# PSUM bank for the group-variance matmul in the normalisation prologue of a three-direction conv-GRU kernel with hand-placed semaphores

A Trainium2 kernel in raw Bass, reviewed for correctness before it was run.

## The reference

~~~python
import numpy as np
import jax
import jax.numpy as jnp
def _softmax(x, axis=-1):
    return jax.nn.softmax(x, axis=axis)
def _gelu(x):
    return jax.nn.gelu(x, approximate=True)
def _silu(x):
    return jax.nn.silu(x)
def _sigmoid(x):
    return jax.nn.sigmoid(x)
def _layernorm(x, axis=-1, eps=1e-05):
    m = jnp.mean(x, axis=axis, keepdims=True)
    v = jnp.var(x, axis=axis, keepdims=True)
    return (x - m) / jnp.sqrt(v + eps)
def _scatter_add(tgt, idx, src, axis=0):
    return tgt.at[idx].add(src)
def _segment_sum(src, seg, n):
    return jax.ops.segment_sum(src, seg, n)
kernel_name = 'mk_conv_preact_d1_conv_nchw256_r2_446599'
def setup_inputs(seed: int=0):
    np.random.seed(seed)
    _w = jnp.asarray
    def _rec_inputs():
        import jax
        import jax.numpy as jnp
        _gk = jax.random.key(seed)
        x = 7.22e-05 + 1 * jax.random.normal(jax.random.fold_in(_gk, 1), (8, 128, 32, 32), jnp.float32)
        return x
    x = _rec_inputs()
    def _L0_conv_setup():
        import jax, jax.numpy as jnp
        import numpy as np
        from jax import lax
        B, C, H, W = (8, 128, 32, 32)
        def _conv1d(x, w, b):
            y = lax.conv_general_dilated(x, w, (1,), ((1, 1),), dimension_numbers=('NCH', 'OIH', 'NCH'))
            return y + b[None, :, None]
        def _gru_step(x, h, wih, whh):
            gi = x @ wih.T
            gh = h @ whh.T
            ir, iz, i_n = jnp.split(gi, 3, axis=-1)
            hr, hz, h_n = jnp.split(gh, 3, axis=-1)
            r = jax.nn.sigmoid(ir + hr)
            z = jax.nn.sigmoid(iz + hz)
            n = jnp.tanh(i_n + r * h_n)
            return (1.0 - z) * n + z * h
        def _direction(xs, wih, whh, cw, cb):
            T, b, c, L = xs.shape
            def step(h, xr):
                xi = xr.transpose(0, 2, 1).reshape(b * L, c)
                out = _gru_step(xi, h, wih, whh)
                ctx = out.reshape(b, L, c).transpose(0, 2, 1)
                h_new = jnp.tanh(_conv1d(ctx, cw, cb)).transpose(0, 2, 1).reshape(b * L, c)
                return (h_new, ctx)
            h0 = jnp.zeros((b * L, c), xs.dtype)
            _, ctxs = lax.scan(step, h0, xs)
            return ctxs
        key = jax.random.key(seed)
        ks = jax.random.split(key, 20)
        s = 1.0 / np.sqrt(C)
        d = {'x': jax.random.normal(ks[0], (B, C, H, W), jnp.float32)}
        names = ['d', 'u', 'l', 'r']
        for i, nm in enumerate(names):
            d[f'wih_{nm}'] = jax.random.normal(ks[1 + 4 * i], (3 * C, C), jnp.float32) * s
            d[f'whh_{nm}'] = jax.random.normal(ks[2 + 4 * i], (3 * C, C), jnp.float32) * s
            d[f'cw_{nm}'] = jax.random.normal(ks[3 + 4 * i], (C, C, 3), jnp.float32) * s
            d[f'cb_{nm}'] = jnp.zeros((C,), jnp.float32)
        d['w_comb'] = jax.random.normal(ks[17], (C, 4 * C), jnp.float32) * (1.0 / np.sqrt(4 * C))
        d['b_comb'] = jnp.zeros((C,), jnp.float32)
        return d
    _L0_conv_all = _L0_conv_setup()
    _L0_conv_in = {k: v for k, v in _L0_conv_all.items() if k in ('wih_d', 'whh_d', 'cw_d', 'cb_d', 'wih_u', 'whh_u', 'cw_u', 'cb_u', 'wih_l', 'whh_l', 'cw_l', 'cb_l', 'wih_r', 'whh_r', 'cw_r', 'cb_r', 'w_comb', 'b_comb')}
    del _L0_conv_all
    return {'x': x, 'L0_conv_wih_d': _L0_conv_in['wih_d'], 'L0_conv_whh_d': _L0_conv_in['whh_d'], 'L0_conv_cw_d': _L0_conv_in['cw_d'], 'L0_conv_cb_d': _L0_conv_in['cb_d'], 'L0_conv_wih_u': _L0_conv_in['wih_u'], 'L0_conv_whh_u': _L0_conv_in['whh_u'], 'L0_conv_cw_u': _L0_conv_in['cw_u'], 'L0_conv_cb_u': _L0_conv_in['cb_u'], 'L0_conv_wih_l': _L0_conv_in['wih_l'], 'L0_conv_whh_l': _L0_conv_in['whh_l'], 'L0_conv_cw_l': _L0_conv_in['cw_l'], 'L0_conv_cb_l': _L0_conv_in['cb_l'], 'L0_conv_wih_r': _L0_conv_in['wih_r'], 'L0_conv_whh_r': _L0_conv_in['whh_r'], 'L0_conv_cw_r': _L0_conv_in['cw_r'], 'L0_conv_cb_r': _L0_conv_in['cb_r'], 'L0_conv_w_comb': _L0_conv_in['w_comb'], 'L0_conv_b_comb': _L0_conv_in['b_comb']}
def reference(x, L0_conv_wih_d, L0_conv_whh_d, L0_conv_cw_d, L0_conv_cb_d, L0_conv_wih_u, L0_conv_whh_u, L0_conv_cw_u, L0_conv_cb_u, L0_conv_wih_l, L0_conv_whh_l, L0_conv_cw_l, L0_conv_cb_l, L0_conv_wih_r, L0_conv_whh_r, L0_conv_cw_r, L0_conv_cb_r, L0_conv_w_comb, L0_conv_b_comb):
    import jax
    import jax.numpy as jnp
    def _L0_conv_ref(x, wih_d, whh_d, cw_d, cb_d, wih_u, whh_u, cw_u, cb_u, wih_l, whh_l, cw_l, cb_l, wih_r, whh_r, cw_r, cb_r, w_comb, b_comb):
        import jax, jax.numpy as jnp
        import numpy as np
        from jax import lax
        B, C, H, W = (8, 128, 32, 32)
        def _conv1d(x, w, b):
            y = lax.conv_general_dilated(x, w, (1,), ((1, 1),), dimension_numbers=('NCH', 'OIH', 'NCH'))
            return y + b[None, :, None]
        def _gru_step(x, h, wih, whh):
            gi = x @ wih.T
            gh = h @ whh.T
            ir, iz, i_n = jnp.split(gi, 3, axis=-1)
            hr, hz, h_n = jnp.split(gh, 3, axis=-1)
            r = jax.nn.sigmoid(ir + hr)
            z = jax.nn.sigmoid(iz + hz)
            n = jnp.tanh(i_n + r * h_n)
            return (1.0 - z) * n + z * h
        def _direction(xs, wih, whh, cw, cb):
            T, b, c, L = xs.shape
            def step(h, xr):
                xi = xr.transpose(0, 2, 1).reshape(b * L, c)
                out = _gru_step(xi, h, wih, whh)
                ctx = out.reshape(b, L, c).transpose(0, 2, 1)
                h_new = jnp.tanh(_conv1d(ctx, cw, cb)).transpose(0, 2, 1).reshape(b * L, c)
                return (h_new, ctx)
            h0 = jnp.zeros((b * L, c), xs.dtype)
            _, ctxs = lax.scan(step, h0, xs)
            return ctxs
        b, c, h, w = x.shape
        xs_h = x.transpose(2, 0, 1, 3)
        ctx_above = _direction(xs_h, wih_d, whh_d, cw_d, cb_d).transpose(1, 2, 0, 3)
        ctx_below = _direction(xs_h[::-1], wih_u, whh_u, cw_u, cb_u)[::-1].transpose(1, 2, 0, 3)
        xs_w = x.transpose(3, 0, 1, 2)
        _unused_left = _direction(xs_w, wih_l, whh_l, cw_l, cb_l)
        ctx_left = _direction(xs_w[::-1], wih_r, whh_r, cw_r, cb_r)[::-1].transpose(1, 2, 3, 0)
        ctx_right = jnp.zeros_like(ctx_left)
        context_map = jnp.concatenate([ctx_above, ctx_below, ctx_left, ctx_right], axis=1)
        out = jnp.einsum('bchw,oc->bohw', context_map, w_comb) + b_comb[None, :, None, None]
        return out
    def _gn(v, G=32, eps=1e-05):
        B_, C_, H_, W_ = v.shape
        g = v.reshape(B_, G, C_ // G, H_, W_)
        m = jnp.mean(g, axis=(2, 3, 4), keepdims=True)
        s = jnp.var(g, axis=(2, 3, 4), keepdims=True)
        return ((g - m) / jnp.sqrt(s + eps)).reshape(v.shape)
    def _ln_c(v, eps=1e-06):
        m = jnp.mean(v, axis=1, keepdims=True)
        s = jnp.var(v, axis=1, keepdims=True)
        return (v - m) / jnp.sqrt(s + eps)
    def _ln_t(v, eps=1e-05):
        m = jnp.mean(v, axis=-1, keepdims=True)
        s = jnp.var(v, axis=-1, keepdims=True)
        return (v - m) / jnp.sqrt(s + eps)
    def _to_tokens(v):
        B_, C_, H_, W_ = v.shape
        return v.reshape(B_, C_, H_ * W_).transpose(0, 2, 1)
    def _from_tokens(t, like):
        B_, C_, H_, W_ = like.shape
        return t.transpose(0, 2, 1).reshape(B_, C_, H_, W_)
    x = x + _L0_conv_ref(_gn(x), L0_conv_wih_d, L0_conv_whh_d, L0_conv_cw_d, L0_conv_cb_d, L0_conv_wih_u, L0_conv_whh_u, L0_conv_cw_u, L0_conv_cb_u, L0_conv_wih_l, L0_conv_whh_l, L0_conv_cw_l, L0_conv_cb_l, L0_conv_wih_r, L0_conv_whh_r, L0_conv_cw_r, L0_conv_cb_r, L0_conv_w_comb, L0_conv_b_comb)
    return x
_drawn_inputs = setup_inputs
def setup_inputs(seed=0):
    import zlib
    import numpy as np
    out = dict(_drawn_inputs(seed))
    spreads = {'L0_conv_cb_d': (0.0, 0.1),
     'L0_conv_cb_u': (0.0, 0.272),
     'L0_conv_cb_l': (0.0, 0.1),
     'L0_conv_cb_r': (0.0, 0.1),
     'L0_conv_b_comb': (0.0, 0.1)}
    factors = {}
    for name, (base, spread) in spreads.items():
        noise = np.random.default_rng([zlib.crc32(name.encode()), seed]).standard_normal(out[name].shape)
        drawn = base * np.exp(spread * noise) if base else spread * noise
        out[name] = jnp.asarray(drawn.astype(out[name].dtype))
    for name, factor in factors.items():
        out[name] = (out[name] * factor).astype(out[name].dtype)
    return out
~~~

## The kernel before

This version failed with a data race:

~~~text
PsumBankConflict: PSUM bank conflict (core 0): PE WRITE(conv_bank_1) and the earlier DVE READ(conv_bank_1) both use PSUM bank 7, partitions 0-31, and nothing orders them: the earlier instruction is DVE instruction #30 and engine PE is only synchronized with DVE instructions through #29. Two engines may not access one 2048-byte PSUM bank within the same 32-partition quadrant at the same time, reads included and whether or not their bytes overlap (here partitions 0-127 on DVE and 0-127 on PE): the bank is one single-ported RAM per partition and the hardware does not arbitrate. On trn2 the NEFF runs to completion and NRT reports TRAINIUM_NC_ERROR_TYPE_PSUM_COLLISION (NRT_EXEC_COMPLETED_WITH_ERR, code 1004), a colliding read can return corrupted data and a colliding Activation or DVE write is mostly dropped; measured for every pairing of a PE write, an Activation read or write and a DVE read or write in one block, clean across quadrants and across banks. Order the two with a semaphore wait, or put them on different banks. (neuron-cc's scheduler fences such pairs, in a pass concourse does not run; Tile serializes the accesses to each PSUM bank.)
Prior Instruction I-773 : DVE TensorCopy out=[dt.float32@gmean_set:[[8, 128], [1, 8]]] in=[dt.float32@conv_bank_1_set:[[512, 128], [1, 8]]] 
[cut]
~~~

~~~python
import concourse.bass as bass
import concourse.mybir as mybir
B, C, H, W = 8, 128, 32, 32
GROUPS = 32
GROUP_C = C // GROUPS
LINE = W
STEPS = H
COLS = B * LINE
PAD = LINE + 2
SPACE = H * W
DIRS = 3
GATES = 3
TAPS = 3
DIR_BLOCKS = 2 * GATES + TAPS
BLOCKS = DIRS + DIRS * DIR_BLOCKS
SETS = 2 * DIRS + 1
EPS = 1e-5
ACT_SCALE = 512.0
W_TOP = 2.0 ** 14
LEAST_SUM = 2.0 ** -100
HI, LO = 0, 1
COMB = DIRS
OUT_COLS = 512
CHUNK_ROWS = OUT_COLS // W
CHUNKS_B = SPACE // OUT_COLS
RING = 4
COMB_SET = SETS - 1
ACT_IMAGES = (2, 5)
ACT_NORMED = (5, 6, 7)
SET_GROUPS = ((0, 2), (2, SETS))
UNROLLED = 11
FRONT_WARM, CHAIN_WARM, LAST_WARM = 12, 4, 6
class Cells:
    def __init__(self, rows, cols=(0, W)):
        self.rows, self.cols = slice(*rows), slice(*cols)
        self.shape = rows[1] - rows[0], cols[1] - cols[0]
FIRST_ROWS, LAST_ROWS = Cells((0, 2)), Cells((H - 2, H))
LAST_COLS = Cells((2, H - 2), (W - 4, W))
SPLIT_IN_BLOCK = {
    (0, 0): LAST_COLS,
    (1, 0): Cells((2, 4), (0, W - 4)),
    (1, 1): Cells((H - 4, H - 2), (0, W - 4)),
    (1, 2): Cells((4, 6), (0, W - 4)),
    (2, 0): Cells((8, H - 8), (W - 8, W - 4)),
    (2, 1): Cells((H - 6, H - 4), (0, W - 4)),
    (2, 2): Cells((6, 8), (0, W - 4)),
    (3, 0): Cells((H - 8, H - 6), (0, W - 4)),
    (4, 0): Cells((8, 10), (0, W - 8)),
    (4, 2): Cells((H - 10, H - 8), (0, W - 8)),
    (5, 1): Cells((12, H - 12), (W - 12, W - 8)),
    (6, 0): Cells((10, 12), (0, W - 8)),
    (6, 2): Cells((H - 12, H - 10), (0, W - 8)),
    (7, 2): Cells((12, 14), (0, W - 12)),
    (8, 1): Cells((14, 16), (0, W - 12)),
    (9, 0): Cells((16, 18), (0, W - 12)),
    (9, 2): Cells((18, 20), (0, W - 12)),
}
SPLIT_BLOCKS = sorted(SPLIT_IN_BLOCK)
WAIT_SPLITS = ((0, 0), (1, 2), (2, 0), (3, 2), (4, 0), (7, 2), (8, 0), (10, 1))
SPLITS = 2 + len(SPLIT_BLOCKS)
def splits_before(t, j):
    return 2 + sum(block < (t, j) for block in SPLIT_BLOCKS)
UNITS = ("in 0", "rec 0", "conv 0", "in 1", "in 2", "conv 1", "rec 1", "conv 2", "rec 2", "comb")
UNIT_IN_BLOCK = {(0, 0): "in 2", (0, 1): "conv 1", (0, 2): "rec 1", (1, 0): "conv 2", (1, 1): "rec 2",
                 (3, 1): "comb"}
CORE_ON_ACT = {(0, 1): (5,), (0, 2): (6,), (1, 0): (7,)}
CORE_ON_DVE = {(0, 1): (0, 1), (0, 2): (2, 3), (1, 0): (4,)}
def build(nc, x_d, w_d, bias_d, out_d):
    from contextlib import ExitStack
    f32, f16, i32 = mybir.dt.float32, mybir.dt.float16, mybir.dt.int32
    ALU, ACT = mybir.AluOpType, mybir.ActivationFunctionType
    with ExitStack() as ctx:
        def sb(name, shape, dt):
            return ctx.enter_context(nc.sbuf_tensor(name, shape, dt))
        def sem(name):
            return ctx.enter_context(nc.semaphore(name))
        def per_dir(name):
            return [sem(f"{name}_{k}") for k in range(DIRS)]
        ctx_store = [sb(f"ctx_store_{k}", [C, 2, STEPS, B, PAD], f16) for k in range(DIRS)]
        x_rows = sb("x_rows", [C, 2, H, B, W], f16)
        x_col = sb("x_col", [C, 2, B, H], f16)
        x32 = sb("x32", [C, B, H, W], f32)
        w_parts = sb("w_parts", [C, 2, BLOCKS, C], f16)
        rz = [sb(f"rz_{k}", [C, 2, COLS], f32) for k in range(DIRS)]
        npre = [sb(f"npre_{k}", [C, COLS], f32) for k in range(DIRS)]
        nval = [sb(f"nval_{k}", [C, COLS], f32) for k in range(DIRS)]
        hval = [sb(f"hval_{k}", [C, COLS], f32) for k in range(DIRS)]
        context = [sb(f"context_{k}", [C, B, PAD], f32) for k in range(DIRS)]
        h_parts = [sb(f"h_parts_{k}", [C, 2, COLS], f16) for k in range(DIRS)]
        biases = sb("biases", [C, DIRS + 1], f32)
        abs_sum = sb("abs_sum", [C, SETS], f32)
        pow2 = sb("pow2", [C, SETS], f32)
        w_scale = sb("w_scale", [C, SETS], f32)
        descale = sb("descale", [C, SETS], f32)
        first_sigmoid = sb("first_sigmoid", [C, 1], f32)
        group_avg = sb("group_avg", [C, C], f32)
        unit_diag = sb("unit_diag", [C, C], f32)
        ones = sb("ones", [SETS, C], f32)
        peak = [sb(f"peak_{n}", [SETS, 1], f32) for n in range(2)]
        peak_diag = [sb(f"peak_diag_{n}", [SETS, SETS], f32) for n in range(2)]
        image_sum = sb("image_sum", [C, len(ACT_IMAGES)], f32)
        minus_mean = sb("minus_mean", [C, len(ACT_IMAGES)], f32)
        square_sum = sb("square_sum", [C, len(ACT_IMAGES)], f32)
        stats = sb("stats", [C, B, CHUNKS_B, 6], f32)
        meanvar = sb("meanvar", [C, B, 2], f32)
        gmean = sb("gmean", [C, B], f32)
        dev = sb("dev", [C, B], f32)
        gvar = sb("gvar", [C, B], f32)
        minus_half = sb("minus_half", [C, B], f32)
        x_scale = sb("x_scale", [C, B], f32)
        x_shift = sb("x_shift", [C, B], f32)
        w32 = ctx_store[1][:].rearrange("p a t b l -> p (a t b l)")[:, 0:2 * BLOCKS * C] \
            .bitcast(f32).rearrange("p (n c) -> p n c", n=BLOCKS)
        unused = ctx_store[2][:].rearrange("p a t b l -> p (a t b l)")
        magnitudes = unused[:, 0:2 * BLOCKS * C].bitcast(f32).rearrange("p (n c) -> p n c", n=BLOCKS)
        summed = unused[:, 2 * BLOCKS * C:2 * BLOCKS * C + 4 * SPACE * len(ACT_IMAGES)].bitcast(f32) \
            .rearrange("p (i h w) -> p i h w", i=2 * len(ACT_IMAGES), h=H)
        y_sb = x_rows[:].rearrange("p a h b w -> p (a h b w)").bitcast(f32) \
            .rearrange("p (n s) -> p n s", n=B * CHUNKS_B)
        def bank(name):
            return ctx.enter_context(nc.psum_tensor(name, [C, 512], f32))
        rz_bank = [bank(f"rz_bank_{k}") for k in range(DIRS)]
        n_bank = [bank(f"n_bank_{k}") for k in range(DIRS)]
        conv_bank = [bank(f"conv_bank_{i}") for i in range(2)]
        y_bank = [rz_bank[0], n_bank[0], rz_bank[1], n_bank[1]]
        y_col_bank = [conv_bank[0], conv_bank[1], rz_bank[2], n_bank[2]]
        peak_bank = [conv_bank[0], n_bank[2]]
        avg_bank = conv_bank[1]
        w_loaded = [sem(f"w_loaded_{k}") for k in range(DIRS + 1)]
        bias_loaded = sem("bias_loaded")
        x_loaded = [sem(f"x_loaded_{b}") for b in range(B)]
        pool_built = sem("pool_built")
        sides_zero = sem("sides_zero")
        stats_done = sem("stats_done")
        aggr_done = sem("aggr_done")
        act_stats = sem("act_stats")
        act_moments = sem("act_moments")
        mean_avg = sem("mean_avg")
        dve_chain = sem("dve_chain")
        spread_done = sem("spread_done")
        var_avg = sem("var_avg")
        var_eps = sem("var_eps")
        pow_done = sem("pow_done")
        x_factor = sem("x_factor")
        x_normed = sem("x_normed")
        x_normed_act = sem("x_normed_act")
        x_hi_done = sem("x_hi_done")
        x_lo_done = sem("x_lo_done")
        x_col_done = sem("x_col_done")
        sum_done = sem("sum_done")
        sums_turned = sem("sums_turned")
        peak_done = sem("peak_done")
        peak_spread = sem("peak_spread")
        scale_done = sem("scale_done")
        w_hi_done = sem("w_hi_done")
        w_lo_done = sem("w_lo_done")
        rz_ready = per_dir("rz_ready")
        n_ready = per_dir("n_ready")
        conv_ready = per_dir("conv_ready")
        sig_done = per_dir("sig_done")
        rh_done = per_dir("rh_done")
        npre_done = per_dir("npre_done")
        n_done = per_dir("n_done")
        zn_done = per_dir("zn_done")
        ctx_done = per_dir("ctx_done")
        ctx_hi_done = per_dir("ctx_hi_done")
        ctx_lo_done = per_dir("ctx_lo_done")
        h_done = per_dir("h_done")
        h_hi_done = per_dir("h_hi_done")
        h_lo_done = per_dir("h_lo_done")
        y_ready = sem("y_ready")
        y_rows_summed = sem("y_rows_summed")
        x_biased = sem("x_biased")
        y_summed = sem("y_summed")
        y_stored = sem("y_stored")
        def line(k, step):
            return step if k == 0 else step * -1 + (STEPS - 1)
        def lagged(t, j, lag):
            return (j - lag) % DIRS, t + (j - lag) // DIRS
        def exists(step, last=STEPS - 1):
            return not isinstance(step, int) or 0 <= step <= last
        def is_first(step):
            return isinstance(step, int) and step == 0
        def blocks(eng, block):
            for t in range(UNROLLED):
                for j in range(DIRS):
                    block(t, j)
            with eng.Fori(UNROLLED, STEPS - 1) as t:
                for j in range(DIRS):
                    block(t, j)
            for t in (STEPS - 1, STEPS):
                for j in range(DIRS):
                    block(t, j)
        def ahead(eng, *operands):
            for x in operands:
                if isinstance(x, int):
                    continue
                if isinstance(x, bass.AP):
                    eng.lower_ap(x)
                else:
                    eng.compute_val(x)
        def context_lines(k, s, part):
            return ctx_store[k][:, part, line(k, s), :, :].rearrange("p b l -> p (b l)")
        def w_block(part, k, n):
            return w_parts[:, part, DIRS + k * DIR_BLOCKS + n, :]
        def gate_scale(k):
            return descale[:, 2 * k:2 * k + 1]
        def residual(c):
            b, part = divmod(c, CHUNKS_B)
            return x32[:, b, part * CHUNK_ROWS:(part + 1) * CHUNK_ROWS, :].rearrange("p h w -> p (h w)")
        def conv_scale(k):
            return descale[:, 2 * k + 1:2 * k + 2]
        def edges(ap):
            return ap.rearrange("p (g r) w -> p g (r w)", r=2)[:, 0:H // 2:H // 2 - 1, :]
        def strip(ap):
            return ap[:, LAST_COLS.rows, LAST_COLS.cols]
        def core(ap):
            return ap[:, LAST_COLS.rows, 0:LAST_COLS.cols.start]
        def all_images(ap, cells):
            return ap[:, cells.rows, :, cells.cols].rearrange("p h b w -> p b h w")
        def unit_blocks(unit):
            kind, *k = UNITS[unit].split()
            if kind == "comb":
                return COMB_SET, 0, DIRS
            k = int(k[0])
            first = DIRS + k * DIR_BLOCKS + GATES * ("in", "rec", "conv").index(kind)
            return 2 * k + (kind == "conv"), first, first + GATES
        def merged(ap):
            return ap.rearrange("p n c -> p (n c)")
        block = ctx.enter_context(nc.Block())
        @block.sync
        def _(sp):
            def load_weights(k):
                lo, hi = (DIRS + k * DIR_BLOCKS, DIRS + (k + 1) * DIR_BLOCKS) if k != COMB else (0, DIRS)
                sp.dma_start(w32[:, lo:hi, :], w_d[:, lo * C:hi * C].rearrange("p (n c) -> p n c", c=C)) \
                    .then_inc(w_loaded[k], 16)
            load_weights(0)
            for b in range(B):
                sp.dma_start(x32[:, b, :, :], x_d[b, :, :, :]).then_inc(x_loaded[b], 16)
            for k in (1, 2, COMB):
                load_weights(k)
            sp.dma_start(biases[:], bias_d).then_inc(bias_loaded, 16)
            sp.wait_ge(x_lo_done, SPLITS)
            for b in range(B):
                sp.dma_start(x32[:, b, :, :], x_d[b, :, :, :]).then_inc(x_loaded[b], 16)
            for c in range(B * CHUNKS_B):
                b, part = divmod(c, CHUNKS_B)
                sp.wait_ge(y_summed, c + 1)
                sp.dma_start(out_d[b, :, part * CHUNK_ROWS:(part + 1) * CHUNK_ROWS, :]
                             .rearrange("c h w -> c (h w)"), y_sb[:, c, :]) \
                    .then_inc(y_stored, 16)
            sp.wait_ge(y_stored, 16 * B * CHUNKS_B)
        @block.gpsimd
        def _(pool):
            nc.gpsimd.memset(minus_half[:], -0.5)
            nc.gpsimd.memset(group_avg[:], 1.0 / GROUP_C).then_inc(pool_built, 1)
            groups = group_avg[:].rearrange("p (g c) -> p g c", g=GROUPS)
            pool.wait_ge(pool_built, 1)
            nc.gpsimd.affine_select(out=groups, in_=groups, compare_op=ALU.is_ge, fill=0.0, base=0,
                                    pattern=[[-GROUP_C, GROUPS], [0, GROUP_C]],
                                    channel_multiplier=1).then_inc(pool_built, 1)
            pool.wait_ge(pool_built, 2)
            nc.gpsimd.affine_select(out=groups, in_=groups, compare_op=ALU.is_ge, fill=0.0,
                                    base=GROUP_C - 1, pattern=[[GROUP_C, GROUPS], [0, GROUP_C]],
                                    channel_multiplier=-1).then_inc(pool_built, 1)
            nc.gpsimd.memset(ones[:], 1.0)
            nc.gpsimd.memset(unit_diag[:], 1.0).then_inc(pool_built, 1)
            pool.wait_ge(pool_built, 4)
            nc.gpsimd.affine_select(out=unit_diag[:], in_=unit_diag[:], compare_op=ALU.is_ge, fill=0.0, base=0,
                                    pattern=[[-1, C]], channel_multiplier=1).then_inc(pool_built, 1)
            pool.wait_ge(pool_built, 5)
            nc.gpsimd.affine_select(out=unit_diag[:], in_=unit_diag[:], compare_op=ALU.is_ge, fill=0.0, base=0,
                                    pattern=[[1, C]], channel_multiplier=-1).then_inc(pool_built, 1)
            for k in range(DIRS):
                nc.gpsimd.memset(context[k][:, :, 0:PAD:PAD - 1], 0.0).then_inc(sides_zero, 1)
            pool.wait_ge(var_eps, 1)
            nc.gpsimd.tensor_tensor(out=x_scale[:], in0=gvar[:], in1=minus_half[:], op=ALU.pow) \
                .then_inc(pow_done, 1)
        @block.scalar
        def _(act):
            act.wait_ge(pool_built, 1)
            nc.scalar.activation(first_sigmoid[:], minus_half[:, 0:1], ACT.Sigmoid)
            moments = [0]
            def moment(instruction):
                moments[0] += 1
                instruction.then_inc(act_moments, 1)
                act.wait_ge(act_moments, moments[0])
            def magnitude_sums(k):
                act.wait_ge(w_loaded[k], 16)
                for n, lo, hi in WEIGHT_SETS[2 * k:2 * k + 2]:
                    nc.scalar.activation(magnitudes[:, lo:hi, :], w32[:, lo:hi, :], ACT.Abs,
                                         accum_out=abs_sum[:, n:n + 1]).then_inc(sum_done, 1)
            def image_moments(b):
                i = ACT_IMAGES.index(b)
                act.wait_ge(x_loaded[b], 16)
                moment(nc.scalar.activation(summed[:, 2 * i, :, :], x32[:, b, :, :], ACT.Identity,
                                            accum_out=image_sum[:, i:i + 1]))
                moment(nc.scalar.activation(minus_mean[:, i:i + 1], image_sum[:, i:i + 1], ACT.Copy,
                                            scale=-1.0 / SPACE))
                nc.scalar.activation(meanvar[:, b, 0:1], minus_mean[:, i:i + 1], ACT.Copy, scale=-1.0) \
                    .then_inc(act_stats, 1)
                moment(nc.scalar.activation(summed[:, 2 * i + 1, :, :], x32[:, b, :, :], ACT.Square,
                                            bias=minus_mean[:, i:i + 1], accum_out=square_sum[:, i:i + 1]))
                nc.scalar.activation(meanvar[:, b, 1:2], square_sum[:, i:i + 1], ACT.Copy, scale=1.0 / SPACE) \
                    .then_inc(act_stats, 1)
            def weights_hi(unit):
                n, lo, hi = unit_blocks(unit)
                act.wait_ge(scale_done, 1 if n < SET_GROUPS[0][1] else 2)
                nc.scalar.activation(w_parts[:, HI, lo:hi, :], w32[:, lo:hi, :], ACT.Copy,
                                     scale=w_scale[:, n:n + 1]).then_inc(w_hi_done, 1)
            def normalise(b, cells):
                act.wait_ge(x_factor, 1)
                nc.scalar.activation(cells(x32[:, b, :, :]), cells(x32[:, b, :, :]), ACT.Identity,
                                     bias=x_shift[:, b:b + 1], scale=x_scale[:, b:b + 1]) \
                    .then_inc(x_normed_act, 1)
            def x_hi(cells, normed):
                act.wait_ge(x_normed, normed * (B - len(ACT_NORMED)))
                act.wait_ge(x_normed_act, normed * len(ACT_NORMED))
                nc.scalar.activation(all_images(x_rows[:, HI, :, :, :], cells),
                                     x32[:, :, cells.rows, cells.cols], ACT.Copy).then_inc(x_hi_done, 1)
            magnitude_sums(0)
            image_moments(ACT_IMAGES[0])
            for unit in range(3):
                weights_hi(unit)
            image_moments(ACT_IMAGES[1])
            for k in (1, 2, COMB):
                magnitude_sums(k)
            for b in ACT_NORMED:
                normalise(b, edges)
            x_hi(FIRST_ROWS, 1)
            x_hi(LAST_ROWS, 1)
            for b in ACT_NORMED:
                normalise(b, strip)
            weights_hi(UNITS.index("in 1"))
            act.wait_ge(bias_loaded, 16)
            act.wait_ge(sides_zero, DIRS)
            def column(s):
                nc.scalar.activation(x_col[:], x_rows[:, :, :, :, line(2, s)].rearrange("p a h b -> p a b h"),
                                     ACT.Copy).then_inc(x_col_done, 1)
            def gates(k, s):
                act.wait_ge(rz_ready[k], s + 1)
                nc.scalar.activation(rz[k][:].rearrange("p g c -> p (g c)"), rz_bank[k][:],
                                     ACT.Sigmoid, scale=gate_scale(k)).then_inc(sig_done[k], 1)
            def new_value(k, s):
                if is_first(s):
                    act.wait_ge(n_ready[k], 1)
                    nc.scalar.activation(nval[k][:], n_bank[k][:, 0:COLS], ACT.Tanh,
                                         scale=gate_scale(k)).then_inc(n_done[k], 1)
                else:
                    act.wait_ge(npre_done[k], s)
                    nc.scalar.activation(nval[k][:], npre[k][:], ACT.Tanh).then_inc(n_done[k], 1)
            def hidden(k, s):
                act.wait_ge(conv_ready[k], s + 1)
                nc.scalar.activation(hval[k][:], conv_bank[k % 2][:, 0:COLS], ACT.Tanh,
                                     bias=biases[:, k:k + 1], scale=conv_scale(k)).then_inc(h_done[k], 1)
            def context_hi(k, s):
                act.wait_ge(ctx_done[k], s + 1)
                nc.scalar.activation(context_lines(k, s, HI), context[k][:].rearrange("p b l -> p (b l)"),
                                     ACT.Copy, scale=ACT_SCALE).then_inc(ctx_hi_done[k], 1)
            def hidden_hi(k, s):
                act.wait_ge(h_done[k], s + 1)
                nc.scalar.activation(h_parts[k][:, HI, :], hval[k][:], ACT.Copy, scale=ACT_SCALE) \
                    .then_inc(h_hi_done[k], 1)
            def steps(t, j):
                now, nxt, before = lagged(t, j, 0), lagged(t, j, -1), lagged(t, j, 1)
                starting = is_first(t)
                if exists(now[1]):
                    ahead(act, now[1], now[1] + 1, line(*now) * (B * PAD))
                    new_value(*now)
                if exists(before[1], STEPS - 2) and not starting:
                    hidden(*before)
                if exists(nxt[1]):
                    gates(*nxt)
                if isinstance(t, int):
                    if (t, j) in UNIT_IN_BLOCK:
                        weights_hi(UNITS.index(UNIT_IN_BLOCK[t, j]))
                    for b in CORE_ON_ACT.get((t, j), ()):
                        normalise(b, core)
                    if (t, j) in SPLIT_IN_BLOCK:
                        x_hi(SPLIT_IN_BLOCK[t, j], 2 if t == 0 else 3)
                if exists(now[1]):
                    context_hi(*now)
                if exists(before[1], STEPS - 2):
                    if starting:
                        hidden(*before)
                    hidden_hi(*before)
                if isinstance(t, int) and (t, j) == (0, 0):
                    act.wait_ge(x_lo_done, splits_before(0, 1))
                    column(0)
                if j == DIRS - 1 and exists(t + 1):
                    if isinstance(t, int) and (t + 1) % 4 == 0 and t < UNROLLED:
                        act.wait_ge(x_lo_done, splits_before(t, j))
                    column(t + 1)
            gates(0, 0)
            blocks(act, steps)
            for c in range(B * CHUNKS_B):
                act.wait_ge(x_loaded[c // CHUNKS_B], 32)
                nc.scalar.activation(residual(c), residual(c), ACT.Identity,
                                     bias=biases[:, DIRS:DIRS + 1]).then_inc(x_biased, 1)
        @block.vector
        def _(dve):
            chained = [0]
            def chain(instruction):
                chained[0] += 1
                instruction.then_inc(dve_chain, 1)
                dve.wait_ge(dve_chain, chained[0])
            counted = [0]
            def image_stats(b):
                dve.wait_ge(x_loaded[b], 16)
                for i in range(CHUNKS_B):
                    rows = slice(i * CHUNK_ROWS, (i + 1) * CHUNK_ROWS)
                    nc.vector.bn_stats(out=stats[:, b, i, :],
                                       in_=x32[:, b, rows, :].rearrange("p h w -> p (h w)")) \
                        .then_inc(stats_done, 1)
                counted[0] += CHUNKS_B
                dve.wait_ge(stats_done, counted[0])
                nc.vector.bn_aggr(out=meanvar[:, b, :], in_=stats[:, b, :, :].rearrange("p i s -> p (i s)")) \
                    .then_inc(aggr_done, 1)
            def spread():
                dve.wait_ge(mean_avg, 1)
                chain(nc.vector.tensor_tensor(out=dev[:], in0=meanvar[:, :, 0], in1=avg_bank[:, 0:B],
                                              op=ALU.subtract))
                chain(nc.vector.tensor_tensor(out=dev[:], in0=dev[:], in1=dev[:], op=ALU.mult))
                nc.vector.tensor_tensor(out=dev[:], in0=dev[:], in1=meanvar[:, :, 1],
                                        op=ALU.add).then_inc(spread_done, 1)
                nc.vector.tensor_copy(gmean[:], avg_bank[:, 0:B])
            def variance():
                dve.wait_ge(var_avg, 1)
                nc.vector.tensor_scalar(gvar[:], avg_bank[:, B:2 * B], EPS, ACT_SCALE ** -2, ALU.add,
                                        ALU.mult).then_inc(var_eps, 1)
            def shift():
                dve.wait_ge(pow_done, 1)
                nc.vector.scalar_tensor_tensor(x_shift[:], gmean[:], -1.0, x_scale[:],
                                               ALU.mult, ALU.mult).then_inc(x_factor, 1)
            def normalise(b, cells):
                nc.vector.tensor_scalar(cells(x32[:, b, :, :]), cells(x32[:, b, :, :]),
                                        gmean[:, b:b + 1], x_scale[:, b:b + 1],
                                        ALU.subtract, ALU.mult).then_inc(x_normed, 1)
            lo_count = [0]
            def x_lo(cells):
                lo_count[0] += 1
                dve.wait_ge(x_hi_done, lo_count[0])
                nc.vector.tensor_tensor(out=all_images(x_rows[:, LO, :, :, :], cells),
                                        in0=x32[:, :, cells.rows, cells.cols],
                                        in1=all_images(x_rows[:, HI, :, :, :], cells),
                                        op=ALU.subtract).then_inc(x_lo_done, 1)
            def weights_lo(unit):
                n, lo, hi = unit_blocks(unit)
                dve.wait_ge(w_hi_done, unit + 1)
                nc.vector.scalar_tensor_tensor(merged(w_parts[:, LO, lo:hi, :]), merged(w32[:, lo:hi, :]),
                                               w_scale[:, n:n + 1], merged(w_parts[:, HI, lo:hi, :]),
                                               ALU.mult, ALU.subtract).then_inc(w_lo_done, 1)
            def sets_peak(n):
                sets = SET_GROUPS[n][1] - SET_GROUPS[n][0]
                dve.wait_ge(sums_turned, n + 1)
                chain(nc.vector.tensor_reduce(peak[n][0:sets, :], peak_bank[n][0:sets, 0:C],
                                              mybir.AxisListType.X, ALU.max))
                nc.vector.tensor_scalar(peak_diag[n][0:sets, 0:sets], unit_diag[0:sets, 0:sets],
                                        peak[n][0:sets, :], LEAST_SUM, ALU.mult, ALU.max) \
                    .then_inc(peak_done, 1)
            def weight_scales(n):
                sets = slice(*SET_GROUPS[n])
                count = sets.stop - sets.start
                dve.wait_ge(peak_spread, n + 1)
                chain(nc.vector.tensor_scalar(pow2[:, sets].bitcast(i32),
                                              peak_bank[n][:, C:C + count].bitcast(i32), 0x7F800000, None,
                                              ALU.bitwise_and))
                chain(nc.vector.tensor_scalar(descale[:, sets], pow2[:, sets], 1.0 / (W_TOP * ACT_SCALE), None,
                                              ALU.mult))
                chain(nc.vector.reciprocal(w_scale[:, sets], pow2[:, sets]))
                nc.vector.tensor_scalar(w_scale[:, sets], w_scale[:, sets], W_TOP, None, ALU.mult) \
                    .then_inc(scale_done, 1)
            dve_normed = [b for b in range(B) if b not in ACT_NORMED]
            image_stats(0)
            sets_peak(0)
            image_stats(1)
            weight_scales(0)
            image_stats(3)
            image_stats(4)
            weights_lo(0)
            weights_lo(1)
            image_stats(6)
            image_stats(7)
            spread()
            weights_lo(2)
            variance()
            shift()
            for b in dve_normed:
                normalise(b, edges)
            sets_peak(1)
            x_lo(FIRST_ROWS)
            weight_scales(1)
            x_lo(LAST_ROWS)
            for b in dve_normed:
                normalise(b, strip)
            weights_lo(UNITS.index("in 1"))
            def lines(ap):
                return ap.rearrange("p (b l) -> p b l", b=B)
            def blend(k, s):
                zh, z = rz[k][:, 0, :], rz[k][:, 1, :]
                dve.wait_ge(n_done[k], s + 1)
                if is_first(s):
                    dve.wait_ge(sig_done[k], 1)
                nc.vector.scalar_tensor_tensor(nval[k][:], z, 1.0, nval[k][:], ALU.subtract,
                                               ALU.mult).then_inc(zn_done[k], 1)
                dve.wait_ge(zn_done[k], s + 1)
                if is_first(s):
                    nc.vector.tensor_scalar(context[k][:, :, 1:1 + LINE], lines(nval[k][:]), -1.0, None,
                                            ALU.mult).then_inc(ctx_done[k], 1)
                else:
                    nc.vector.tensor_tensor(out=context[k][:, :, 1:1 + LINE], in0=lines(zh),
                                            in1=lines(nval[k][:]), op=ALU.subtract).then_inc(ctx_done[k], 1)
            def reset_hidden(k, s):
                dve.wait_ge(sig_done[k], s + 1)
                dve.wait_ge(n_ready[k], s + 1)
                nc.vector.scalar_tensor_tensor(npre[k][:], n_bank[k][:, COLS:2 * COLS], gate_scale(k),
                                               rz[k][:, 0, :], ALU.mult, ALU.mult).then_inc(rh_done[k], 1)
            def context_lo(k, s):
                dve.wait_ge(ctx_hi_done[k], s + 1)
                nc.vector.scalar_tensor_tensor(
                    context_lines(k, s, LO), context[k][:].rearrange("p b l -> p (b l)"), ACT_SCALE,
                    context_lines(k, s, HI), ALU.mult, ALU.subtract).then_inc(ctx_lo_done[k], 1)
            def tanh_argument(k, s):
                dve.wait_ge(rh_done[k], s)
                nc.vector.scalar_tensor_tensor(npre[k][:], n_bank[k][:, 0:COLS], gate_scale(k),
                                               npre[k][:], ALU.mult, ALU.add).then_inc(npre_done[k], 1)
            def hidden_lo(k, s):
                dve.wait_ge(h_hi_done[k], s + 1)
                nc.vector.scalar_tensor_tensor(h_parts[k][:, LO, :], hval[k][:], ACT_SCALE,
                                               h_parts[k][:, HI, :], ALU.mult,
                                               ALU.subtract).then_inc(h_lo_done[k], 1)
            def z_times_h(k):
                nc.vector.tensor_tensor(out=rz[k][:, 0, :], in0=rz[k][:, 1, :], in1=hval[k][:], op=ALU.mult)
            def steps(t, j):
                now, nxt, before = lagged(t, j, 0), lagged(t, j, -1), lagged(t, j, 1)
                if exists(now[1]):
                    ahead(dve, now[1] + 1, context_lines(*now, HI), context_lines(*now, LO))
                    blend(*now)
                if exists(nxt[1]) and not is_first(nxt[1]):
                    reset_hidden(*nxt)
                if exists(now[1]):
                    if isinstance(t, int):
                        if (t, j) in UNIT_IN_BLOCK:
                            weights_lo(UNITS.index(UNIT_IN_BLOCK[t, j]))
                        for b in CORE_ON_DVE.get((t, j), ()):
                            normalise(b, core)
                        if (t, j) in SPLIT_IN_BLOCK:
                            x_lo(SPLIT_IN_BLOCK[t, j])
                    context_lo(*now)
                if exists(nxt[1]) and not is_first(nxt[1]):
                    tanh_argument(*nxt)
                if exists(before[1], STEPS - 2):
                    hidden_lo(*before)
                if exists(nxt[1]) and not is_first(nxt[1]):
                    z_times_h(nxt[0])
            dve.wait_ge(sides_zero, DIRS)
            blocks(dve, steps)
            for c in range(B * CHUNKS_B):
                dve.wait_ge(y_ready, c + 1)
                dve.wait_ge(x_biased, c + 1)
                nc.vector.scalar_tensor_tensor(y_sb[:, c, :], y_bank[c % RING][:],
                                               descale[:, COMB_SET:COMB_SET + 1], residual(c),
                                               ALU.mult, ALU.add).then_inc(y_rows_summed, 1)
                dve.wait_ge(y_rows_summed, c + 1)
                y_rows = y_sb[:, c, :].rearrange("p (h w) -> p h w", h=CHUNK_ROWS)
                nc.vector.scalar_tensor_tensor(
                    y_rows, y_col_bank[c % RING][:].rearrange("p (w h) -> p h w", w=W),
                    descale[:, COMB_SET:COMB_SET + 1], y_rows, ALU.mult, ALU.add).then_inc(y_summed, 1)
        @block.tensor
        def _(pe):
            def turn_sums(n):
                first, end = SET_GROUPS[n]
                pe.wait_ge(sum_done, end)
                nc.tensor.matmul(peak_bank[n][0:end - first, 0:C], abs_sum[:, first:end], unit_diag[:],
                                 start=True, stop=True).then_inc(sums_turned, 1)
            def spread_peaks(n):
                first, end = SET_GROUPS[n]
                pe.wait_ge(peak_done, n + 1)
                nc.tensor.matmul(peak_bank[n][:, C:C + end - first], ones[0:end - first, :],
                                 peak_diag[n][0:end - first, 0:end - first], start=True, stop=True) \
                    .then_inc(peak_spread, 1)
            def warm(products):
                for _ in range(products):
                    nc.tensor.matmul(rz_bank[2][:], w_block(HI, 0, 0),
                                     merged(w_parts[:, HI, DIRS:DIRS + OUT_COLS // C, :]),
                                     start=True, stop=True, skip_group_check=True)
            pe.wait_ge(pool_built, 6)
            turn_sums(0)
            spread_peaks(0)
            pe.wait_ge(w_hi_done, 2)
            warm(FRONT_WARM)
            pe.wait_ge(aggr_done, B - len(ACT_IMAGES))
            pe.wait_ge(act_stats, 2 * len(ACT_IMAGES))
            nc.tensor.matmul(avg_bank[:, 0:B], group_avg[:], meanvar[:, :, 0],
                             start=True, stop=True).then_inc(mean_avg, 1)
            warm(CHAIN_WARM)
            pe.wait_ge(spread_done, 1)
            nc.tensor.matmul(avg_bank[:, B:2 * B], group_avg[:], dev[:],
                             start=True, stop=True).then_inc(var_avg, 1)
            warm(CHAIN_WARM)
            turn_sums(1)
            spread_peaks(1)
            warm(LAST_WARM)
            def passes(out, k, n, parts, hi_or_lo, start=False, stop=False):
                last = nc.tensor.matmul(out, w_block(HI, k, n), parts(hi_or_lo), start=start,
                                        stop=stop and hi_or_lo == LO, skip_group_check=True)
                if hi_or_lo == HI:
                    last = nc.tensor.matmul(out, w_block(LO, k, n), parts(HI), start=False, stop=False,
                                            skip_group_check=True)
                return last
            def input_products(k, s):
                first = is_first(s)
                def x_parts(part):
                    store = x_col if k == 2 else x_rows[:, :, line(k, s), :, :]
                    return store[:, part, :, :].rearrange("p b l -> p (b l)")
                ahead(pe, s, x_parts(HI), x_parts(LO))
                if k == 2:
                    pe.wait_ge(x_col_done, s + 1)
                if not first:
                    pe.wait_ge(sig_done[k], s)
                for gate in range(2):
                    out = rz_bank[k][:, gate * COLS:(gate + 1) * COLS]
                    passes(out, k, gate, x_parts, HI, start=gate == 0)
                    last = passes(out, k, gate, x_parts, LO, stop=first and gate == 1)
                if first:
                    last.then_inc(rz_ready[k], 1)
                elif isinstance(s, int) and s == 1:
                    pe.wait_ge(n_done[k], 1)
                else:
                    pe.wait_ge(npre_done[k], s - 1)
                passes(n_bank[k][:, 0:COLS], k, 2, x_parts, HI, start=True)
                last = passes(n_bank[k][:, 0:COLS], k, 2, x_parts, LO, stop=first)
                if first:
                    last.then_inc(n_ready[k], 1)
            def hidden_products(k, s):
                def parts(part):
                    return h_parts[k][:, part, :]
                pe.wait_ge(h_hi_done[k], s)
                for gate in range(2):
                    passes(rz_bank[k][:, gate * COLS:(gate + 1) * COLS], k, GATES + gate, parts, HI)
                pe.wait_ge(h_lo_done[k], s)
                for gate in range(2):
                    last = passes(rz_bank[k][:, gate * COLS:(gate + 1) * COLS], k, GATES + gate, parts, LO,
                                  stop=gate == 1)
                last.then_inc(rz_ready[k], 1)
                passes(n_bank[k][:, COLS:2 * COLS], k, GATES + 2, parts, HI)
                passes(n_bank[k][:, COLS:2 * COLS], k, GATES + 2, parts, LO, stop=True) \
                    .then_inc(n_ready[k], 1)
            def convolution(k, s):
                out = conv_bank[k % 2][:, 0:COLS].rearrange("p (b l) -> p b l", b=B)
                def tap_lines(part, tap):
                    return ctx_store[k][:, part, line(k, s), :, tap:tap + LINE]
                ahead(pe, s + 1, *(tap_lines(part, tap) for part in (HI, LO) for tap in range(TAPS)))
                pe.wait_ge(ctx_hi_done[k], s + 1)
                if k == 2:
                    pe.wait_ge(h_done[0], s + 1)
                elif not is_first(s):
                    pe.wait_ge(h_done[1 if k == 1 else 2], s)
                for part in (HI, LO):
                    if part == LO:
                        pe.wait_ge(ctx_lo_done[k], s + 1)
                    for tap in range(TAPS):
                        last = passes(out, k, 2 * GATES + tap,
                                      lambda p: tap_lines(p, tap), part,
                                      start=part == HI and tap == 0, stop=tap == TAPS - 1)
                last.then_inc(conv_ready[k], 1)
            def chunk_part(c, k):
                b, part = divmod(c, CHUNKS_B)
                rows = slice(part * CHUNK_ROWS, (part + 1) * CHUNK_ROWS)
                out = y_bank[c % RING][:].rearrange("p (h w) -> p h w", h=CHUNK_ROWS)
                def ctx_part(p):
                    return ctx_store[k][:, p, rows, b, 1:1 + LINE]
                nc.tensor.matmul(out, w_parts[:, HI, k, :], ctx_part(HI), start=k == 0, stop=False,
                                 skip_group_check=True)
                nc.tensor.matmul(out, w_parts[:, LO, k, :], ctx_part(HI), start=False, stop=False,
                                 skip_group_check=True)
                return nc.tensor.matmul(out, w_parts[:, HI, k, :], ctx_part(LO), start=False,
                                        stop=k == 1, skip_group_check=True)
            def chunk_columns(c):
                b, part = divmod(c, CHUNKS_B)
                out = y_col_bank[c % RING][:].rearrange("p (w h) -> p w h", w=W)
                def ctx_part(p):
                    return ctx_store[2][:, p, :, b, 1 + part * CHUNK_ROWS:1 + (part + 1) * CHUNK_ROWS]
                nc.tensor.matmul(out, w_parts[:, HI, 2, :], ctx_part(HI), start=True, stop=False,
                                 skip_group_check=True)
                nc.tensor.matmul(out, w_parts[:, LO, 2, :], ctx_part(HI), start=False, stop=False,
                                 skip_group_check=True)
                return nc.tensor.matmul(out, w_parts[:, HI, 2, :], ctx_part(LO), start=False, stop=True,
                                        skip_group_check=True)
            def steps(t, j):
                k, s = lagged(t, j, 2)
                if isinstance(s, int) and s == 0:
                    pe.wait_ge(w_lo_done, UNITS.index(f"conv {k}") + 1)
                if exists(s, STEPS - 2):
                    convolution(k, s)
                if j == 2 and isinstance(t, int) and t == STEPS - 1:
                    pe.wait_ge(w_lo_done, len(UNITS))
                    pe.wait_ge(npre_done[0], STEPS - 1)
                    pe.wait_ge(ctx_lo_done[0], STEPS)
                    for c in (0, 1):
                        chunk_part(c, 0)
                k, s = lagged(t, j, 0)
                if isinstance(s, int) and s == 1:
                    pe.wait_ge(w_lo_done, UNITS.index(f"rec {k}") + 1)
                if exists(s) and not is_first(s):
                    hidden_products(k, s)
                k, s = lagged(t, j, -1)
                if isinstance(t, int) and t < UNROLLED and (t, j) in WAIT_SPLITS:
                    pe.wait_ge(x_lo_done, splits_before(t, j))
                if isinstance(s, int) and s == 0:
                    pe.wait_ge(w_lo_done, UNITS.index(f"in {k}") + 1)
                if exists(s):
                    input_products(k, s)
            pe.wait_ge(x_lo_done, 1)
            pe.wait_ge(w_lo_done, 1)
            input_products(0, 0)
            blocks(pe, steps)
            pe.wait_ge(npre_done[1], STEPS - 1)
            for c in (2, 3):
                chunk_part(c, 0)
            pe.wait_ge(ctx_lo_done[1], STEPS)
            for c in range(RING):
                chunk_part(c, 1)
            pe.wait_ge(ctx_lo_done[2], STEPS)
            for c in range(RING):
                chunk_columns(c).then_inc(y_ready, 1)
            for c in range(RING, B * CHUNKS_B):
                pe.wait_ge(y_summed, c - RING + 1)
                for k in range(DIRS - 1):
                    chunk_part(c, k)
                chunk_columns(c).then_inc(y_ready, 1)
def _weight_sets():
    sets = []
    for k in range(DIRS):
        first = DIRS + k * DIR_BLOCKS
        conv = first + 2 * GATES
        sets += [(2 * k, first, conv), (2 * k + 1, conv, first + DIR_BLOCKS)]
    return sets + [(COMB_SET, 0, DIRS)]
WEIGHT_SETS = _weight_sets()
def kernel(**inputs):
    import numpy as np
    import concourse.bacc as bacc
    from concourse.bass_utils import run_bass_kernel_spmd
    blocks = [np.asarray(inputs["L0_conv_w_comb"]).T.reshape(DIRS + 1, C, C)[:DIRS]
              .transpose(1, 0, 2).reshape(C, DIRS * C)]
    for d in ("d", "u", "r"):
        blocks.append(np.asarray(inputs[f"L0_conv_wih_{d}"]).T)
        blocks.append(np.asarray(inputs[f"L0_conv_whh_{d}"]).T)
        blocks.append(np.asarray(inputs[f"L0_conv_cw_{d}"]).transpose(1, 2, 0).reshape(C, TAPS * C))
    arrays = {
        "x": np.ascontiguousarray(inputs["x"]),
        "weights": np.ascontiguousarray(np.concatenate(blocks, axis=1)),
        "biases": np.ascontiguousarray(np.stack(
            [np.asarray(inputs[n]) for n in ("L0_conv_cb_d", "L0_conv_cb_u", "L0_conv_cb_r", "L0_conv_b_comb")],
            axis=1)),
    }
    nc = bacc.Bacc("TRN2", target_bir_lowering=False, num_devices=1)
    aps = [nc.dram_tensor(f"{n}_dram", a.shape, mybir.dt.from_np(a.dtype), kind="ExternalInput").ap()
           for n, a in arrays.items()]
    out = nc.dram_tensor("out_dram", (B, C, H, W), mybir.dt.float32, kind="ExternalOutput").ap()
    build(nc, *aps, out)
    return run_bass_kernel_spmd(nc, [{f"{n}_dram": a for n, a in arrays.items()}], core_ids=[0]).results[0]["out_dram"]
~~~

## The change

The change gives the group-variance product its own PSUM bank, `var_bank = rz_bank[0]`. The group means stay in `avg_bank`, so the vector engine can copy `gmean` out of the mean bank while the tensor engine writes the variances. `rz_bank[0]` is idle until the first input product of direction 0, so no bank or semaphore is added. The rest of the pipeline keeps its schedule: split-f16 weights and inputs are prepared inside the first blocks, while three recurrences run staggered by one block each.

~~~diff
--- before.py
+++ after.py
@@ -124,9 +124,9 @@
         conv_bank = [bank(f"conv_bank_{i}") for i in range(2)]
         y_bank = [rz_bank[0], n_bank[0], rz_bank[1], n_bank[1]]
         y_col_bank = [conv_bank[0], conv_bank[1], rz_bank[2], n_bank[2]]
         peak_bank = [conv_bank[0], n_bank[2]]
-        avg_bank = conv_bank[1]
+        avg_bank, var_bank = conv_bank[1], rz_bank[0]
         w_loaded = [sem(f"w_loaded_{k}") for k in range(DIRS + 1)]
         bias_loaded = sem("bias_loaded")
         x_loaded = [sem(f"x_loaded_{b}") for b in range(B)]
         pool_built = sem("pool_built")
@@ -425,9 +425,9 @@
                                         op=ALU.add).then_inc(spread_done, 1)
                 nc.vector.tensor_copy(gmean[:], avg_bank[:, 0:B])
             def variance():
                 dve.wait_ge(var_avg, 1)
-                nc.vector.tensor_scalar(gvar[:], avg_bank[:, B:2 * B], EPS, ACT_SCALE ** -2, ALU.add,
+                nc.vector.tensor_scalar(gvar[:], var_bank[:, 0:B], EPS, ACT_SCALE ** -2, ALU.add,
                                         ALU.mult).then_inc(var_eps, 1)
             def shift():
                 dve.wait_ge(pow_done, 1)
                 nc.vector.scalar_tensor_tensor(x_shift[:], gmean[:], -1.0, x_scale[:],
@@ -594,9 +594,9 @@
             nc.tensor.matmul(avg_bank[:, 0:B], group_avg[:], meanvar[:, :, 0],
                              start=True, stop=True).then_inc(mean_avg, 1)
             warm(CHAIN_WARM)
             pe.wait_ge(spread_done, 1)
-            nc.tensor.matmul(avg_bank[:, B:2 * B], group_avg[:], dev[:],
+            nc.tensor.matmul(var_bank[:, 0:B], group_avg[:], dev[:],
                              start=True, stop=True).then_inc(var_avg, 1)
             warm(CHAIN_WARM)
             turn_sums(1)
             spread_peaks(1)
~~~

## The check

The check is the build for the chip, then a run in the instruction-level simulator with its race detector on. The run must end, and the outputs must be finite and agree with the reference within bounds. The ways it can end:

A. it passes
B. a data race: two accesses to the same memory (SBUF, PSUM or DRAM) that nothing orders, a PSUM bank conflict among them
C. a semaphore race: a wait that different increments can meet, or an increment or clear that is not ordered with a wait and can change what the wait sees
D. deadlock or hang: instructions wait on each other for ever, whether the build finds the cycle, the simulator stops, or the run times out
E. NaN or inf turns up in an output or on the way
F. wrong values: finite, but they differ from the reference by more than the check allows
G. a read of memory that was never written or still holds another tile's data, or an access out of bounds
H. the build refuses the kernel: no space, an operand or instruction that the hardware rules do not allow, or a check of the builder such as low-precision accumulation
I. the chip stops the program with an error

## The review, before the run

**The changed bank.** The variance matmul writes `var_bank[:, 0:B]` after `pe.wait_ge(spread_done, 1)`. DVE reads it after `dve.wait_ge(var_avg, 1)`. The next writer of `rz_bank[0]` is `input_products(0, 0)`, after `pe.wait_ge(x_lo_done, 1)`. That increment comes from a DVE instruction later than `variance()`, so the read is ordered. `warm` writes `rz_bank[2]`, another bank.

The `gmean` copy reads `conv_bank[1]`, whose next writer is `convolution(1, 0)`, well behind `x_lo_done`. The Trainium skill's "PSUM — Partial Sum Buffer" asks for ordering per bank and quadrant, and that now holds here.

**Prologue, safe.**
- `sum_done` reaches 2 and then 7, and `peak_done`, `peak_spread` and `scale_done` each reach 2, in an order that closes.
- `gmean` to `shift()` is ordered through `var_eps` and `pow_done`.
- Image 2 reaches DVE through `act_stats` and `mean_avg`.
- `n_bank[2]` is read by `weight_scales(1)` before `x_lo_done` reaches 2, and PE waits for 2 at block (0,0).

**Steady state, safe.**
- `rz_bank` reuse waits on `sig_done`, `n_bank` on `npre_done` (on `n_done` for step 1), and the shared `conv_bank[0]` on `h_done[0]` and `h_done[2]`.
- `x_col` reuse is covered because `new_value(2, t)` depends on `n_ready[2]`.
- The row and column splits cover every cell, and each `WAIT_SPLITS` count includes the rows then read.
- `w32` shares storage with HI lines 0 to 28 of `ctx_store[1]`. Direction 1 runs from line 31 down, so each weight block is consumed before it is overwritten.

**Numerics.** Scaled weights stay below 2^15 and inputs near 512·5, both inside f16. Hi/lo products keep enough precision.

**Weights converted inside the blocks: least trust.** `UNIT_IN_BLOCK` puts "conv 2" (index 7) in block (1,0). ACT's `steps(1, 0)` runs in this order:
1. `new_value(0, 1)`.
2. `hidden(2, 0)`, because `before` is `lagged(1, 0, 1)` = (2, 0) and `starting` is false at t = 1.
3. `gates(1, 1)`.
4. Only then `weights_hi(7)`.

`hidden(2, 0)` executes `act.wait_ge(conv_ready[k], s + 1)`, so it needs `conv_ready[2]` ≥ 1. The only source is `convolution(2, 0)`, in PE block (1,1). Before it PE executes `pe.wait_ge(w_lo_done, UNITS.index(f"conv {k}") + 1)`, which is 8.

`w_lo_done` is 4 before the blocks, then 5, 6 and 7 after (0,0), (0,1) and (0,2). The eighth comes from DVE's `weights_lo(7)` in (1,0), which waits for `w_hi_done` ≥ 8. The eighth `w_hi_done` is ACT's `weights_hi(7)`, still behind `hidden(2, 0)`.

The ring is therefore ACT on `conv_ready[2]`, PE on `w_lo_done`, and DVE unable to supply it. DVE in fact stops earlier, in `reset_hidden(1, 1)`, waiting for `sig_done[1]` ≥ 2 from the `gates(1, 1)` that ACT has not reached. Every other instruction still to increment these semaphores stands behind one of these waits.

At t = 0 the branch `if starting: hidden(*before)` comes after the weights, and "conv 1" in (0,1) works because PE first waits for it in block (1,0). A second ring stands behind the first: `gates(2, 1)` in ACT block (1,1) needs `hidden_products(2, 1)`. That product waits for `w_lo_done` ≥ 9 ("rec 2"), whose HI half ACT makes after `gates(2, 1)` in the same block.

The earlier version stopped in the prologue, at the bank conflict, so its run says nothing about block (1,0). Nothing between the variance matmul and block (1,0) appears to fail first.

Chances: A 4%, B 3%, C 1%, D 88%, E 0.5%, F 1.5%, G 1%, H 0.5%, I 0.5%.

Forecast: D

## The result

The version deadlocked.

~~~text
DeadlockException: Deadlock detected!
simulate(): machine quiescent with 9 timeline(s) still parked — deadlock:
  core 0 I-1644: parked on SemWait { wait: SyncWait { sync_type: semaphore, id: 137, ant_name: Some("w_lo_done"), wait_mode: sem_ge_imm, wait_value: Some(8), wait_reg: None }, receive_overhead_ns: 12 }
  core 0 I-234: parked on SemWait { wait: SyncWait { sync_type: semaphore, id: 146, ant_name: Some("conv_ready_2"), wait_mode: sem_ge_imm, wait_value: Some(1), wait_reg: None }, receive_overhead_ns: 8 }
  core 0 I-236: parked on DeviceAcquire { device: Engine { engine: Activation, component: WAIT_STAGE }, role: OTHER, parts: DeviceParts { mask: 65535, mode: 0 } }
  core 0 I-238: parked on DeviceAcquire { device: Engine { engine: Activation, component: WAIT_STAGE }, role: OTHER, parts: DeviceParts { mask: 65535, mode: 0 } }
  core 0 I-240: parked on DeviceAcquire { device: Engine { engine: Activation, component: WAIT_STAGE }, role: OTHER, parts: DeviceParts { mask: 65535, mode: 0 } }
  core 0 I-242: parked on DeviceAcquire { device: Engine { engine: Activation, component: WAIT_STAGE }, role: OTHER, parts: DeviceParts { mask: 65535, mode: 0 } }
  core 0 I-3134: parked on SemWait { wait: SyncWait { sync_type: semaphore, id: 96, ant_name: Some("barrier_Pool_Activation_PE_DVE_SP_gather"), wait_mode: sem_ge_imm, wait_value: Some(4), wait_reg: None }, receive_overhead_ns: 8 }
  core 0 I-66: parked on SemWait { wait: SyncWait { sync_type: semaphore, id: 129, ant_name: Some("x_lo_done"), wait_mode: sem_ge_imm, wait_value: Some(19), wait_reg: None }, receive_overhead_ns: 0 }
  core 0 I-857: parked on SemWait { wait: SyncWait { sync_type: semaphore, id: 148, ant_name: Some("sig_done_1"), wait_mode: sem_ge_imm, wait_value: Some(2), wait_reg: None }, receive_overhead_ns: 11 }
  Core 0: ACT waits for PE, PE waits for DVE, DVE waits for ACT.
  The program has branches, so an instruction said to be still to come may never run.
  Core 0: ACT is stuck at I-234 (Activation, kernel.py:354): conv_ready_2 (Sem146) is 0 and must be >= 1. PE I-1654 (Matmult, kernel.py:605) would add 1, but comes 9 instructions after I-1644, where PE is stuck; 11 more instructions would add to it.
  Core 0: PE is stuck at I-1644 (EventSemaphore, just before kernel.py:605): w_lo_done (Sem137) is 7 and must be >= 8. DVE I-860 (TensorScalarPtr, kernel.py:450) would add 1, but comes 2 instructions after I-857, where DVE is stuck; 2 more instructions would add to it.
[cut]
~~~

## The repair

A later version passed the same check. Against the failing version:

~~~diff
--- before.py
+++ after.py
@@ -61,8 +61,8 @@
 def splits_before(t, j):
     return 2 + sum(block < (t, j) for block in SPLIT_BLOCKS)
 UNITS = ("in 0", "rec 0", "conv 0", "in 1", "in 2", "conv 1", "rec 1", "conv 2", "rec 2", "comb")
-UNIT_IN_BLOCK = {(0, 0): "in 2", (0, 1): "conv 1", (0, 2): "rec 1", (1, 0): "conv 2", (1, 1): "rec 2",
-                 (3, 1): "comb"}
+UNITS_IN_BLOCK = {(0, 0): ("in 2", "conv 1"), (0, 1): ("rec 1",), (0, 2): ("conv 2",), (1, 0): ("rec 2",),
+                  (3, 1): ("comb",)}
 CORE_ON_ACT = {(0, 1): (5,), (0, 2): (6,), (1, 0): (7,)}
 CORE_ON_DVE = {(0, 1): (0, 1), (0, 2): (2, 3), (1, 0): (4,)}
 def build(nc, x_d, w_d, bias_d, out_d):
@@ -372,8 +372,8 @@
                 if exists(nxt[1]):
                     gates(*nxt)
                 if isinstance(t, int):
-                    if (t, j) in UNIT_IN_BLOCK:
-                        weights_hi(UNITS.index(UNIT_IN_BLOCK[t, j]))
+                    for unit in UNITS_IN_BLOCK.get((t, j), ()):
+                        weights_hi(UNITS.index(unit))
                     for b in CORE_ON_ACT.get((t, j), ()):
                         normalise(b, core)
                     if (t, j) in SPLIT_IN_BLOCK:
@@ -540,8 +540,8 @@
                     reset_hidden(*nxt)
                 if exists(now[1]):
                     if isinstance(t, int):
-                        if (t, j) in UNIT_IN_BLOCK:
-                            weights_lo(UNITS.index(UNIT_IN_BLOCK[t, j]))
+                        for unit in UNITS_IN_BLOCK.get((t, j), ()):
+                            weights_lo(UNITS.index(unit))
                         for b in CORE_ON_DVE.get((t, j), ()):
                             normalise(b, core)
                         if (t, j) in SPLIT_IN_BLOCK:
~~~

## Why

**The fault.** The table `UNIT_IN_BLOCK` makes the "conv 2" weights in block (1, 0). In that block each of ACT and DVE has a wait in front of the conversion that cannot be met until the conversion is finished.

**Code order on each engine.**
- ACT, block (1, 0): `new_value(*now)`, `hidden(*before)` with `before` = (2, 0), `gates(*nxt)` with `nxt` = (1, 1), and only then `weights_hi`. At t = 1 `starting` is false, so the early `hidden` runs. It waits for `conv_ready[2]` ≥ 1.
- PE, block (1, 1): `pe.wait_ge(w_lo_done, UNITS.index(f"conv {k}") + 1)` with k = 2, which is 8, then `convolution(2, 0)`. Its last product gives the first `conv_ready[2]`.
- DVE, block (1, 0): `blend(0, 1)`, then `reset_hidden(1, 1)`, which waits for `sig_done[1]` ≥ 2, then `weights_lo`. `gates(1, 1)` on ACT gives that second `sig_done[1]`, and it stands behind `hidden(2, 0)`.

**The count.** `w_lo_done` is 4 before the blocks and one more after each of (0, 0), (0, 1) and (0, 2), so 7. The message says "w_lo_done (Sem137) is 7 and must be >= 8". It finds I-860 and "2 more instructions" still to come: three units, "conv 2", "rec 2" and "comb".

ACT is parked on `conv_ready_2` ≥ 1, PE on `w_lo_done` ≥ 8 and DVE on `sig_done_1` ≥ 2. The tool's summary is the same ring: "ACT waits for PE, PE waits for DVE, DVE waits for ACT." The wait of I-66 for `x_lo_done` ≥ 19 (`SPLITS`) only follows from it.

**What the change did.** The move to `var_bank` has no part in the ring. The table and the `steps` functions are the same in the version before, whose run stopped at the variance matmul. This run got past that place, so it is the first to show the deadlock.

**The repair.** Moving "conv 2" to (0, 2) breaks the ring that was seen. ACT and DVE each issue their part of that unit before their own block (1, 0), so the eighth increment no longer depends on `hidden(2, 0)`.

Moving "rec 2" from (1, 1) to (1, 0) breaks a second ring. In (1, 1) ACT would run `gates(2, 1)` before `weights_hi`. Those gates need `hidden_products(2, 1)` in PE block (1, 2), which waits for `w_lo_done` ≥ 9. No run shows this ring alone; it follows from the code.

The tuples and the `for unit in UNITS_IN_BLOCK.get((t, j), ())` loops let a block hold two units and keep the order of `UNITS`. That order matters because the wait for a named unit is its index in `UNITS` plus one. After the repair the count is 6, 7, 8 and 9 after the first four blocks, and 10 after (3, 1). PE asks for 5 in (0, 1), 6 and 2 in (1, 0), 8 and 7 in (1, 1), and 9 in (1, 2).

This is a cure: no wait was dropped or lowered, the producers were moved ahead. Moving "conv 1" and "rec 1" earlier is not needed against these rings, since both had completed when the count stood at 7. Putting "rec 1" and "conv 2" together in (0, 2), with "rec 2" in (1, 0), should do as well (not run).

Moving only `weights_hi` ahead of `hidden` on ACT would not be enough (not run). DVE would still stop in `reset_hidden(1, 1)` before `weights_lo`.

## On a chip

It would hang on a chip too, because the engines run their own in-order streams and every increment still missing stands behind one of the three stuck waits. The Trainium skill's "Debugging Trainium Hangs" gives unsatisfiable semaphore waits as a cause of kernel hangs; no chip run is shown.

## The review in hindsight

The forecast and the cause were both right. The deciding step was writing out ACT's order in one block, "Only then `weights_hi(7)`", after finding that `before` is (2, 0) and that `starting` is false at t = 1. It then counted `w_lo_done` to 7 against a wait for 8.

It also placed DVE correctly: "DVE in fact stops earlier, in `reset_hidden(1, 1)`", which the message confirms with `sig_done_1` ≥ 2. The semaphores and values it named for the three engines are the ones printed.

Two further points served it well. It did not take the earlier run as evidence for code that run never reached. It also found the second ring through "rec 2", and the repair moves that unit as well, although no run shows that ring by itself.

## What to carry to other kernels

When one-time preparation work is slotted into a software pipeline, list the waits that stand before it in the same block on each engine. Then check that none of them depends on the work itself through another engine. Do it for the first trips by number, since a branch can make trip 0 safe and trip 1 not. When an earlier version stopped in the prologue, its run says nothing about the loop, so a fix there calls for a fresh trace of everything behind it.
